# A change to a kernel

A Trainium2 kernel in raw Bass. Each change is traced through the code before it is run; then its result is given, and at the end why.

## The inputs

The reference program's inputs, by name, type and shape:

~~~text
x: float32 [1250, 1024]
src: int32 [20000]
dst: int32 [20000]
L0_gnn_rms_w: float32 [1024]
L0_gnn_W_down: float32 [1024, 256]
L0_gnn_Wl: float32 [256, 256]
L0_gnn_Wr: float32 [256, 256]
L0_gnn_att: float32 [4, 64]
L0_gnn_W_up: float32 [256, 1024]
L0_ffn_w_gate: float32 [352, 1024]
L0_ffn_w_up: float32 [352, 1024]
L0_ffn_w_down: float32 [1024, 352]
~~~

## The kernel

This version passes the check below. Parts that the changes do not touch are left out, as marked.

~~~python
from contextlib import ExitStack
import concourse.bass as bass
from concourse import mybir
N, IN, HID, H, D = 1250, 1024, 256, 4, 64
E, INTER, FP4 = 20000, 352, 16
P = 128
NB = 10
BN = N // NB
TILES = -(-E // P)
STEPS = TILES + NB - 1
PAIRS = STEPS // 2
PADDED = STEPS + 4
KC = IN // P
CH = 2 * BN
CHUNKS = N // CH
PARTS = 3
W2 = 2 * HID
GU = 2 * INTER
NQ = IN // FP4
NQH = INTER // FP4
EXT = 2 * H + 1
BIG = 1e30
FAR = 5000.0
RING = 4
SPLIT = 112
QCOLS = (P, P, INTER - 2 * P)
MAGIC = 1.5 * 2.0 ** 22
class Chain:
    def __init__(self, engine, semaphore):
        self.engine, self.semaphore, self.base, self.k = engine, semaphore, 0, 0
    def link(self, instruction):
        instruction.then_inc(self.semaphore, 1)
        self.k += 1
        self.engine.wait_ge(self.semaphore, self.base + self.k)
    def enter(self, index, each):
        self.before, self.each = self.base + self.k, each
        self.base, self.k = self.before + index * each, 0
    def leave(self, times):
        assert self.k == self.each, self.k
        self.base, self.k = self.before + times * self.each, 0
def gnn_ffn(nc, x, xT, src, dst, rms, w_down, w_lr, att, w_up, f_gu, f_down, out, xl_table, gu_table, dn_table):
    fp32, bf16, i32 = mybir.dt.float32, mybir.dt.bfloat16, mybir.dt.int32
    ALU, ACT, AX = mybir.AluOpType, mybir.ActivationFunctionType, mybir.AxisListType
    ctx = ExitStack()
    with ctx:
        def sb(name, shape, dt=fp32):
            return ctx.enter_context(nc.sbuf_tensor(name, shape, dt))
        def sem(name):
            return ctx.enter_context(nc.semaphore(name))
# ... lines 50 to 54 left out
            def take(self, *shape, parts=P):
                size = 1
                for n in shape:
                    size *= n
                view = arena[0:parts, self.at:self.at + size]
                self.at += size
                assert self.at <= STEPS * HID
                if len(shape) == 1:
                    return view
                names = "abcd"[:len(shape)]
                return view.rearrange(f"p ({' '.join(names)}) -> p {' '.join(names)}",
                                      **{c: n for c, n in zip(names[1:], shape[1:])})
# ... lines 67 to 83 left out
        q_out = c0.take(IN)
        q_turned = c0.take(KC, P)
        c1 = Cursor()
        gu_sb = c1.take(KC, GU)
        dn_sb = c1.take(3, IN)
        wu_sb = c1.take(2, IN)
        x1 = c1.take(NB, IN, parts=BN)
        attended = c1.take(HID, parts=BN)
        attendedT = c1.take(2, BN)
        f_y = c1.take(IN, parts=BN)
        f_v = c1.take(IN, parts=BN)
        f_w = c1.take(IN, parts=BN)
        f_m = c1.take(IN, parts=BN)
        f_q = c1.take(IN, parts=BN)
        xqT = c1.take(KC, BN)
        h_e = c1.take(INTER, parts=BN)
        h_s = c1.take(INTER, parts=BN)
        h_y = c1.take(INTER, parts=BN)
        h_v = c1.take(INTER, parts=BN)
        h_w = c1.take(INTER, parts=BN)
        h_m = c1.take(INTER, parts=BN)
        h_q = c1.take(INTER, parts=BN)
        hqT = c1.take(3, BN)
        f_out = c1.take(IN, parts=BN)
        merged = c1.take(NB, HID, parts=BN)
        xl_back = c1.take(NB, HID, parts=BN)
        xr_all = sb("xr_all", [P, NB * PARTS * HID // 2])
        xr_parts = xr_all[0:BN, :].bitcast(bf16).rearrange("p (b a f) -> p b a f", b=NB, a=PARTS)
        self_parts = sb("self_parts", [BN, NB, PARTS, H], bf16)
# ... lines 113 to 136 left out
        q_max = sb("q_max", [P, NQ])
        q_scale = sb("q_scale", [P, NQ])
        stats = sb("stats", [BN, 2, 6])
        mean_var = sb("mean_var", [BN, NB, 2])
        mv = sb("mv", [BN, 2])
        wait_taker = sb("wait_taker", [BN, 3])
        r_a = sb("r_a", [BN, NB])
        r_y = sb("r_y", [BN, NB])
        r_t = sb("r_t", [BN, NB])
        r_half = sb("r_half", [BN, NB])
        neg_mean = sb("neg_mean", [BN, NB])
        extras = xr_all[:, 0:STEPS * EXT].rearrange("p (s e) -> p s e", e=EXT)
        seg_last = sb("seg_last", [PAIRS, 256])
        node_ext = sb("node_ext", [BN, NB, EXT])
        psum = ctx.enter_context(nc.psum_tensor("psum", [P, 8, 512], fp32))
        bank = [psum[:, n, :] for n in range(8)]
# ... lines 153 to 183 left out
            sem(n) for n in ("edges_in", "params_in", "xT_in", "x_in", "lr_in", "att_in"))
        edges_blank, iotas_done, ones_done, idents_done = (
            sem(n) for n in ("edges_blank", "iotas_done", "ones_done", "idents_done"))
        dve_own, act_own, pool_own = sem("dve_own"), sem("act_own"), sem("pool_own")
        passed_ready, tile_no_ready, chosen_ready, step_edges_ready, tables_ready = (
            sem(n) for n in ("passed_ready", "tile_no_ready", "chosen_ready", "step_edges_ready", "tables_ready"))
        wd_ready, c_ready, c_copied, cw_ready, cw_copied = (
# ... lines 191 to 195 left out
        wq_in, wq_ready, wq_turned, wq_copied, wq_stored = (
            sem(n) for n in ("wq_in", "wq_ready", "wq_turned", "wq_copied", "wq_stored"))
        q_exact_in, q_exact = sem("q_exact_in"), sem("q_exact")
# ... lines 199 to 203 left out
        scores_ready, pairs_ready, pairs_copied, ends_ready, ends_turned, runs_ready, runs_turned, max_ready, max_turned = (
            sem(n) for n in ("scores_ready", "pairs_ready", "pairs_copied", "ends_ready", "ends_turned",
                             "runs_ready", "runs_turned", "max_ready", "max_turned"))
        shifted, exp_in, exp_done, sums_open, weighted_ready, step_summed = (
            sem(n) for n in ("shifted", "exp_in", "exp_done", "sums_open", "weighted_ready", "step_summed"))
        merged_ready, zeros_done = sem("merged_ready"), sem("zeros_done")
        weights_back, x_back = sem("weights_back"), sem("x_back")
        attended_ready, attended_turned, attended_copied, up_ready, x1_ready = (
            sem(n) for n in ("attended_ready", "attended_turned", "attended_copied", "up_ready", "x1_ready"))
        f_var_ready, f_power_ready, norm_in, normed, xq_ready, xq_turned, xq_copied = (
            sem(n) for n in ("f_var_ready", "f_power_ready", "norm_in", "normed", "xq_ready", "xq_turned", "xq_copied"))
        gu_ready, rounding_in, h_read, hq_ready, hq_turned, hq_copied, down_ready, out_ready, out_stored = (
            sem(n) for n in ("gu_ready", "rounding_in", "h_read", "hq_ready", "hq_turned", "hq_copied", "down_ready",
                             "out_ready", "out_stored"))
        block = ctx.enter_context(nc.Block())
        FP4_TILES = 6
        DN_TILES = 4
        def gu_rows(t):
            return P if t < 5 else GU - 5 * P
        WQ_STORES = FP4_TILES + 2 * DN_TILES
# ... lines 224 to 235 left out
        def _(sp):
            sp.wait_ge(edges_blank, 1)
            for t, edges in enumerate((src, dst)):
                full = E // P - P
                sp.dma_start(edge_i[:, t, 0, :], edges[0:P * P].rearrange("(p e) -> p e", p=P)).then_inc(edges_in, 16)
                sp.dma_start(edge_i[0:full, t, 1, :],
                             edges[P * P:(P + full) * P].rearrange("(p e) -> p e", p=full)).then_inc(edges_in, 16)
                sp.dma_start(edge_i[full:full + 1, t, 1, 0:E % P],
                             edges[(P + full) * P:E].rearrange("(p e) -> p e", p=1)).then_inc(edges_in, 16)
            sp.dma_start(wd_sb, w_down.rearrange("(c p) f -> p c f", p=P)).then_inc(params_in, 16)
            sp.dma_start(rms_sb[:, :], rms).then_inc(params_in, 16)
            sp.dma_start(xT_sb, xT.rearrange("(c p) n -> p c n", p=P)).then_inc(xT_in, 16)
            sp.dma_start(wlr_sb, w_lr.rearrange("(c p) f -> p c f", p=P)).then_inc(lr_in, 16)
            xv = x.rearrange("(b p) f -> p b f", p=BN)
            sp.dma_start(x_rows[0:SPLIT], xv[0:SPLIT]).then_inc(x_in, 16)
            sp.dma_start(x_rows[SPLIT:BN], xv[SPLIT:BN]).then_inc(x_in, 16)
            sp.dma_start(att_row[:, :], att.partition_broadcast(P)).then_inc(att_in, 16)
            dn_v = f_down.rearrange("(t j p) i -> t p j i", j=2, p=P)
            gu_t = gu_table.rearrange("(c p) n -> p c n", p=P)
            for t in range(FP4_TILES + DN_TILES):
                if t:
                    sp.wait_ge(q_exact_in, t)
                if t < FP4_TILES:
                    n = gu_rows(t)
                    sp.dma_start(q_in[0:n], f_gu[t * P:t * P + n, :]).then_inc(wq_in, 16)
                else:
                    sp.dma_start(q_in[:, 0:2 * INTER].rearrange("p (j i) -> p j i", j=2),
                                 dn_v[t - FP4_TILES]).then_inc(wq_in, 16)
                if t:
                    store_quantised(sp, t - 1, gu_t)
            store_quantised(sp, FP4_TILES + DN_TILES - 1, gu_t)
            sp.wait_ge(lr_scaled, 2 * NB)
            tv = xl_table.rearrange("(b p) f -> p b f", p=BN)
            sp.dma_start(tv[0:SPLIT], xl_sb[0:SPLIT, :, :]).then_inc(xl_stored, 16)
            sp.dma_start(tv[SPLIT:BN], xl_sb[SPLIT:BN, :, :]).then_inc(xl_stored, 16)
            sp.wait_ge(step_summed, PAIRS)
            sp.wait_ge(weighted_ready, PAIRS)
            sp.dma_start(xl_back[0:SPLIT], tv[0:SPLIT]).then_inc(xl_in, 16)
            sp.dma_start(xl_back[SPLIT:BN], tv[SPLIT:BN]).then_inc(xl_in, 16)
            sp.wait_ge(wq_stored, 16 * WQ_STORES)
            sp.dma_start(wu_sb, w_up.rearrange("(c p) f -> p c f", p=P)).then_inc(weights_back, 16)
            sp.dma_start(gu_sb, gu_table.rearrange("(c p) n -> p c n", p=P)).then_inc(weights_back, 16)
            sp.dma_start(dn_sb[:, 0:2, :], dn_table[0:2 * P].rearrange("(c p) n -> p c n", p=P)).then_inc(weights_back, 16)
            sp.dma_start(dn_sb[0:QCOLS[2], 2, :], dn_table[2 * P:INTER]).then_inc(weights_back, 16)
            sp.dma_start(x1[0:SPLIT], xv[0:SPLIT]).then_inc(x_back, 16)
            sp.dma_start(x1[SPLIT:BN], xv[SPLIT:BN]).then_inc(x_back, 16)
            with sp.Fori(0, NB) as b:
                sp.wait_ge(out_ready, b + 2)
                sp.dma_start(out[bass.ds(b * BN, SPLIT), :], f_out[0:SPLIT]).then_inc(out_stored, 16)
                sp.dma_start(out[bass.ds(b * BN + SPLIT, BN - SPLIT), :], f_out[SPLIT:BN]).then_inc(out_stored, 16)
            sp.wait_ge(out_stored, 32 * NB)
        @block.gpsimd
        def _(pool):
            nc.gpsimd.iota(count_i[:, :], pattern=[[1, STEPS]], base=0, channel_multiplier=0).then_inc(iotas_done, 1)
            nc.gpsimd.iota(part_i[:, :], pattern=[[P, 2]], base=0, channel_multiplier=1).then_inc(iotas_done, 1)
            nc.gpsimd.iota(slide_i[:, :], pattern=[[1, P + 3]], base=-1, channel_multiplier=-1).then_inc(iotas_done, 1)
            pool.wait_ge(var_ready, 2)
            nc.gpsimd.tensor_tensor(r_y[:, :], r_a[:, :], r_half[:, :], ALU.pow).then_inc(power_ready, 1)
            pool.wait_ge(xl_stored, 32)
            pool.wait_ge(tables_ready, 1)
            pool.wait_ge(split_done, CHUNKS)
            pool.wait_ge(wq_stored, 16 * WQ_STORES)
            for s in range(STEPS):
                if s >= RING:
                    pool.wait_ge(gathered_in[s % RING], 16 * (s // RING))
                nc.gpsimd.indirect_dma_start(
                    out=gathered[:, s, :], out_offset=None, in_=xl_table[:, :],
                    in_offset=bass.IndirectOffsetOnAxis(ap=idx[:, s:s + 1], axis=0),
                ).then_inc(gathered_in[s % RING], 16)
            with pool.Fori(0, NB) as b:
                pool.wait_ge(f_var_ready, b + 1)
                nc.gpsimd.tensor_tensor(r_y[:, 0:1], r_a[:, 0:1], r_half[:, 0:1], ALU.pow).then_inc(f_power_ready, 1)
        @block.scalar
        def _(act):
            def exact_below(v, w, t):
# ... lines 311 to 376 left out
            for n in range(3):
# ... lines 378 to 381 left out
                else:
                    nc.scalar.activation(seg_pair, bank[2][0:PAIRS, 0:2 * P], ACT.Copy).then_inc(pairs_copied, 1)
            act.wait_ge(exp_in, 1)
            nc.scalar.activation(extras[:, :, 0:H], score[:, :, :], ACT.Exp).then_inc(exp_done, 1)
            nc.scalar.activation(extras[:, :, H:2 * H], dst_self[:, :, :], ACT.Exp, scale=-1.0).then_inc(exp_done, 1)
            with act.Fori(0, NB) as b:
                act.wait_ge(attended_turned, b + 1)
                nc.scalar.activation(attendedT, bank[0][:, 0:2 * BN].rearrange("p (c n) -> p c n", c=2),
                                     ACT.Copy).then_inc(attended_copied, 1)
                act.wait_ge(norm_in, b + 1)
                nc.scalar.activation(f_y, x1[:, bass.ds(b, 1), :].rearrange("p a f -> p (a f)"), ACT.Identity,
                                     bias=r_t[:, 1:2], scale=r_y[:, 1:2]).then_inc(normed, 1)
                act.wait_ge(rounding_in, 2 * b + 1)
                nc.scalar.activation(f_w, f_v, ACT.Copy, scale=1.0 - 2.0 ** -24).then_inc(q_exact, 1)
                for half in range(2):
                    act.wait_ge(xq_turned, 2 * b + half + 1)
                    nc.scalar.activation(xqT[:, 4 * half:4 * half + 4, :],
                                         bank[1 + half][:, 0:4 * BN].rearrange("p (c n) -> p c n", c=4),
                                         ACT.Copy).then_inc(xq_copied, 1)
                act.wait_ge(gu_ready, b + 1)
                nc.scalar.activation(h_e, bank[5][0:BN, 0:INTER], ACT.Exp, scale=-1.0).then_inc(h_read, 1)
                act.wait_ge(rounding_in, 2 * b + 2)
                nc.scalar.activation(h_w, h_v, ACT.Copy, scale=1.0 - 2.0 ** -24).then_inc(q_exact, 1)
                act.wait_ge(hq_turned, b + 1)
                nc.scalar.activation(hqT[:, 0:2, :], bank[7][:, 0:2 * BN].rearrange("p (c n) -> p c n", c=2),
                                     ACT.Copy).then_inc(hq_copied, 1)
                nc.scalar.activation(hqT[0:QCOLS[2], 2, :], bank[7][0:QCOLS[2], 2 * BN:3 * BN],
                                     ACT.Copy).then_inc(hq_copied, 1)
        @block.vector
        def _(dve):
            own = Chain(dve, dve_own)
            link = own.link
            nc.vector.memset(edge_i[:, 0, :, :], 0)
            nc.vector.memset(edge_i[:, 1, :, :], 4000).then_inc(edges_blank, 1)
            nc.vector.memset(ones[:, :], 1.0).then_inc(ones_done, 1)
            nc.vector.memset(wait_taker[:, 0:1], 0.0).then_inc(centred_ready, 2)
            nc.vector.memset(wait_taker[:, 1:2], 0.0).then_inc(out_ready, 1)
            link(nc.vector.memset(r_half[:, :], -0.5))
            dve.wait_ge(iotas_done, 3)
            link(nc.vector.tensor_copy(count_row[:, :], count_i[:, :]))
# ... lines 422 to 457 left out
            dve.wait_ge(params_in, 32)
            nc.vector.tensor_tensor(wd_sb, wd_sb, rms_sb[:, :].unsqueeze(2).broadcast_to([P, KC, HID]),
                                    ALU.mult).then_inc(wd_ready, 1)
            def quantise(y, v, w, m, q, n, width, exact_at, done):
                blocks = width // FP4
                def b3(a):
                    return a.rearrange("p (g e) -> p g e", e=FP4)
                def per_block(a):
                    return a[0:n, 0:blocks].unsqueeze(2).broadcast_to([n, blocks, FP4])
                link(nc.vector.tensor_reduce(q_max[0:n, 0:blocks], b3(y), AX.X, ALU.max, apply_absolute_value=True))
                link(nc.vector.tensor_scalar(q_scale[0:n, 0:blocks], q_max[0:n, 0:blocks], 1.0 / 6.0, 1e-12, ALU.mult, ALU.max))
                link(nc.vector.reciprocal(q_max[0:n, 0:blocks], q_scale[0:n, 0:blocks]))
                nc.vector.tensor_tensor(b3(v), b3(y), per_block(q_max), ALU.mult).then_inc(exact_at[0], 1)
                dve.wait_ge(*exact_at)
                link(nc.vector.tensor_scalar(m.bitcast(i32), v.bitcast(i32), 0x7F800000, None, ALU.bitwise_and))
                link(nc.vector.tensor_scalar(m, m, 1.0, MAGIC, ALU.max, ALU.mult))
                dve.wait_ge(q_exact, done)
                link(nc.vector.tensor_scalar(w.bitcast(i32), w.bitcast(i32), 1, None, ALU.bitwise_or))
                link(nc.vector.tensor_tensor(w, w, m, ALU.add))
                link(nc.vector.tensor_tensor(w, w, m, ALU.subtract))
                return nc.vector.tensor_tensor(b3(q), b3(w), per_block(q_scale), ALU.mult)
            Q_LINKS = 8
            for t in range(FP4_TILES + DN_TILES):
# ... lines 481 to 483 left out
                if t:
                    dve.wait_ge(wq_turned, 2 * t)
                quantise(q_in[0:n, 0:w], q_v[0:n, 0:w], q_w[0:n, 0:w], q_m[0:n, 0:w], q_out[0:n, 0:w],
                         n, w, (q_exact_in, t + 1), t + 1).then_inc(wq_ready, 1)
            dve.wait_ge(x_in, 32)
            for b in range(NB):
                for half in range(2):
# ... lines 491 to 671 left out
            for n in range(NB // 2):
                done = nc.vector.tensor_tensor(merged[:, 2 * n:2 * n + 2, :], merged[:, 2 * n:2 * n + 2, :],
                                               bank[n][0:BN, :].rearrange("p (b f) -> p b f", b=2), ALU.add)
            done.then_inc(merged_ready, 1)
            dve.wait_ge(merged_ready, 1)
            dve.wait_ge(x_back, 32)
            F_LINKS = 3 + 4 + 4 + 2 * Q_LINKS
            with dve.Fori(0, NB) as b:
                own.enter(b, F_LINKS)
                one = bass.ds(b, 1)
                nc.vector.tensor_tensor(attended.rearrange("p (h d) -> p h d", h=H),
                                        merged[:, one, :].rearrange("p a (h d) -> p (a h) d", h=H),
                                        self_score[:, one, :].rearrange("p a h -> p (a h)").unsqueeze(2).broadcast_to([BN, H, D]),
                                        ALU.mult).then_inc(attended_ready, 1)
                for half in range(2):
                    dve.wait_ge(up_ready, 2 * b + half + 1)
                    row = x1[:, one, half * 512:half * 512 + 512].rearrange("p a f -> p (a f)")
                    nc.vector.tensor_tensor(row, row, bank[3 + half][0:BN, :], ALU.add).then_inc(x1_ready, 1)
                dve.wait_ge(x1_ready, 2 * b + 2)
                nc.vector.memset(wait_taker[:, 2:3], 0.0)
                for half in range(2):
                    link(nc.vector.bn_stats(stats[:, half, :],
                                            x1[:, one, half * 512:half * 512 + 512].rearrange("p a f -> p (a f)")))
                    nc.vector.memset(wait_taker[:, 2:3], 0.0)
                link(nc.vector.bn_aggr(mv[:, :], stats[:, :, :].rearrange("p a b -> p (a b)")))
                nc.vector.tensor_scalar(r_a[:, 0:1], mv[:, 1:2], 1e-5, None, ALU.add).then_inc(f_var_ready, 1)
                dve.wait_ge(f_power_ready, b + 1)
                link(nc.vector.tensor_tensor(r_t[:, 0:1], r_y[:, 0:1], r_y[:, 0:1], ALU.mult))
                link(nc.vector.tensor_tensor(r_t[:, 0:1], r_t[:, 0:1], r_a[:, 0:1], ALU.mult))
                link(nc.vector.tensor_scalar(r_t[:, 0:1], r_t[:, 0:1], -0.5, 1.5, ALU.mult, ALU.add))
                link(nc.vector.tensor_tensor(r_y[:, 1:2], r_y[:, 0:1], r_t[:, 0:1], ALU.mult))
                nc.vector.scalar_tensor_tensor(r_t[:, 1:2], mv[:, 0:1], -1.0, r_y[:, 1:2], ALU.mult,
                                               ALU.mult).then_inc(norm_in, 1)
                dve.wait_ge(normed, b + 1)
                quantise(f_y, f_v, f_w, f_m, f_q, BN, IN, (rounding_in, 2 * b + 1), FP4_TILES + DN_TILES + 2 * b + 1).then_inc(xq_ready, 1)
                dve.wait_ge(h_read, b + 1)
                link(nc.vector.tensor_scalar(h_e, h_e, 1.0, None, ALU.add))
                link(nc.vector.reciprocal(h_e, h_e))
                link(nc.vector.tensor_tensor(h_s, bank[5][0:BN, 0:INTER], h_e, ALU.mult))
                link(nc.vector.tensor_tensor(h_y, h_s, bank[6][0:BN, 0:INTER], ALU.mult))
                quantise(h_y, h_v, h_w, h_m, h_q, BN, INTER, (rounding_in, 2 * b + 2), FP4_TILES + DN_TILES + 2 * b + 2).then_inc(hq_ready, 1)
                for half in range(2):
                    dve.wait_ge(down_ready, 2 * b + half + 1)
                    done = nc.vector.tensor_tensor(f_out[:, half * 512:half * 512 + 512],
                                                   x1[:, one, half * 512:half * 512 + 512].rearrange("p a f -> p (a f)"),
                                                   bank[3 + half][0:BN, :], ALU.add)
                done.then_inc(out_ready, 1)
                dve.wait_ge(out_stored, 32 * (b + 1))
            own.leave(NB)
        @block.tensor
        def _(pe):
            mm = nc.tensor.matmul
# ... lines 724 to 796 left out
            def blocks_of(g):
                return [pe.value_load(block_i[0:1, bass.ds(2 * g + u, 1)], min_val=0, max_val=NB - 1) for u in range(2)]
# ... lines 799 to 852 left out
            def sum_step(g, slot, blocks):
                pe.wait_ge(weighted_ready, g + 1)
                for u in range(2):
                    mm(sum_at[0:BN, bass.ds(blocks[u] * HID, HID)], wide_onehot[:, slot, u, :],
                              weighted[:, slot, u * HID:(u + 1) * HID], start=False, stop=True, skip_group_check=True)
                    last = mm(bank[5][0:BN, bass.ds(blocks[u] * EXT, EXT)], wide_onehot[:, slot, u, :],
                              extras[:, bass.ds(2 * g + u, 1), :].rearrange("p a e -> p (a e)"),
                              start=False, stop=True, skip_group_check=True)
                last.then_inc(step_summed, 1)
            with pe.Fori(0, (PAIRS - 1) // 2) as i:
                for u in range(2):
                    g = 2 * i + u
                    sum_step(g, u, blocks_of(g))
            sum_step(PAIRS - 1, 0, blocks_of(PAIRS - 1))
            pe.wait_ge(weights_back, 64)
            with pe.Fori(0, NB) as b:
                pe.wait_ge(attended_ready, b + 1)
                for c in range(2):
                    last = nc.tensor.transpose(bank[0][:, c * BN:(c + 1) * BN], attended[:, c * P:(c + 1) * P],
                                               ident[0:BN, 0:BN])
                last.then_inc(attended_turned, 1)
                pe.wait_ge(attended_copied, b + 1)
                pe.wait_ge(out_ready, b + 1)
                for half in range(2):
                    for c in range(2):
                        last = mm(bank[3 + half][0:BN, :], attendedT[:, c, :], wu_sb[:, c, half * 512:half * 512 + 512],
                                  start=(c == 0), stop=(c == 1))
                    last.then_inc(up_ready, 1)
                pe.wait_ge(xq_ready, b + 1)
                for half in range(2):
                    for c in range(4):
                        k = 4 * half + c
                        last = nc.tensor.transpose(bank[1 + half][:, c * BN:(c + 1) * BN], f_q[:, k * P:(k + 1) * P],
                                                   ident[0:BN, 0:BN])
                    last.then_inc(xq_turned, 1)
                pe.wait_ge(xq_copied, 2 * b + 2)
                for k in range(KC):
                    for half in range(2):
                        last = mm(bank[5 + half][0:BN, 0:INTER], xqT[:, k, :], gu_sb[:, k, half * INTER:(half + 1) * INTER],
                                  start=(k == 0), stop=(k == KC - 1))
                last.then_inc(gu_ready, 1)
                pe.wait_ge(hq_ready, b + 1)
                for k in range(3):
                    last = nc.tensor.transpose(bank[7][0:QCOLS[k], k * BN:(k + 1) * BN], h_q[:, k * P:k * P + QCOLS[k]],
                                               ident[0:BN, 0:BN])
                last.then_inc(hq_turned, 1)
                pe.wait_ge(hq_copied, 2 * b + 2)
                pe.wait_ge(x1_ready, 2 * b + 2)
                for half in range(2):
                    for k in range(3):
                        last = mm(bank[3 + half][0:BN, :], hqT[0:QCOLS[k], k, :], dn_sb[0:QCOLS[k], k, half * 512:half * 512 + 512],
                                  start=(k == 0), stop=(k == 2))
                    last.then_inc(down_ready, 1)
def kernel(x, src, dst, L0_gnn_rms_w, L0_gnn_W_down, L0_gnn_Wl, L0_gnn_Wr, L0_gnn_att, L0_gnn_W_up,
           L0_ffn_w_gate, L0_ffn_w_up, L0_ffn_w_down):
    import numpy as np
    import concourse.bacc as bacc
# ... lines 910 to 926 left out
    args = [nc.dram_tensor(name, a.shape, mybir.dt.from_np(a.dtype), kind="ExternalInput").ap()
            for name, a in arrays.items()]
    fp32 = mybir.dt.float32
    out = nc.dram_tensor("out", (N, IN), fp32, kind="ExternalOutput").ap()
    xl_table = nc.dram_tensor("xl_table", (N, HID), fp32, kind="Internal").ap()
    gu_table = nc.dram_tensor("gu_table", (IN, GU), fp32, kind="Internal").ap()
    dn_table = nc.dram_tensor("dn_table", (INTER, IN), fp32, kind="Internal").ap()
# ... lines 934 to 937 left out
~~~

## The check

Each version is built for the chip and then run in the instruction-level simulator with its race detector on. The run must end, and the outputs must be finite and agree with the reference within bounds. A version can fail by a data race, a semaphore race, a deadlock, NaN or inf, wrong values, a read of memory that it has not written, or a refusal by the build. The simulator fills memory that was never written with NaN and refuses most reads of bytes that still belong to an earlier tile. The race detector takes semaphore waits and drains, with what follows from them, as order. Queue order serves between TensorE's matmuls and transposes, except in the row-tile case below; on another engine it does not order a compute instruction's write after an earlier compute instruction's read, whatever the distance. It also counts as data races, when nothing orders them, two engines on one PSUM bank and 32-partition quadrant, reads included; two matmuls from different row tiles of one tiling mode into one bank and quadrant; and two Pool instructions in which different Q7 cores both read or both write the same 16 partitions, the cores being counted from each operand's start partition. A wait on an engine's compute instruction covers its earlier compute instructions. Most reads of SBUF or PSUM bytes last written under another tensor's name are refused, padding included.

## Change 1, to the kernel above

~~~diff
--- before.py
+++ after.py
@@ -22,6 +22,8 @@
 BIG = 1e30
 FAR = 5000.0
 RING = 4
+UP_BANKS = ((3, 4), (1, 2))
+DOWN_BANKS = (0, 3)
 SPLIT = 112
 QCOLS = (P, P, INTER - 2 * P)
 MAGIC = 1.5 * 2.0 ** 22
@@ -84,12 +86,14 @@
         q_out = c0.take(IN)
         q_turned = c0.take(KC, P)
         c1 = Cursor()
+        xl_back = c1.take(NB, HID, parts=BN)
         gu_sb = c1.take(KC, GU)
         dn_sb = c1.take(3, IN)
         wu_sb = c1.take(2, IN)
         x1 = c1.take(NB, IN, parts=BN)
-        attended = c1.take(HID, parts=BN)
-        attendedT = c1.take(2, BN)
+        BACK_STEPS = -(-c1.at // HID)
+        merged = c1.take(NB, HID, parts=BN)
+        attendedT = c1.take(2, 2, BN)
         f_y = c1.take(IN, parts=BN)
         f_v = c1.take(IN, parts=BN)
         f_w = c1.take(IN, parts=BN)
@@ -104,9 +108,6 @@
         h_m = c1.take(INTER, parts=BN)
         h_q = c1.take(INTER, parts=BN)
         hqT = c1.take(3, BN)
-        f_out = c1.take(IN, parts=BN)
-        merged = c1.take(NB, HID, parts=BN)
-        xl_back = c1.take(NB, HID, parts=BN)
         xr_all = sb("xr_all", [P, NB * PARTS * HID // 2])
         xr_parts = xr_all[0:BN, :].bitcast(bf16).rearrange("p (b a f) -> p b a f", b=NB, a=PARTS)
         self_parts = sb("self_parts", [BN, NB, PARTS, H], bf16)
@@ -145,6 +146,7 @@
         r_t = sb("r_t", [BN, NB])
         r_half = sb("r_half", [BN, NB])
         neg_mean = sb("neg_mean", [BN, NB])
+        shift = neg_mean
         extras = xr_all[:, 0:STEPS * EXT].rearrange("p (s e) -> p s e", e=EXT)
         seg_last = sb("seg_last", [PAIRS, 256])
         node_ext = sb("node_ext", [BN, NB, EXT])
@@ -184,7 +186,7 @@
             sem(n) for n in ("edges_in", "params_in", "xT_in", "x_in", "lr_in", "att_in"))
         edges_blank, iotas_done, ones_done, idents_done = (
             sem(n) for n in ("edges_blank", "iotas_done", "ones_done", "idents_done"))
-        dve_own, act_own, pool_own = sem("dve_own"), sem("act_own"), sem("pool_own")
+        dve_own = sem("dve_own")
         passed_ready, tile_no_ready, chosen_ready, step_edges_ready, tables_ready = (
             sem(n) for n in ("passed_ready", "tile_no_ready", "chosen_ready", "step_edges_ready", "tables_ready"))
         wd_ready, c_ready, c_copied, cw_ready, cw_copied = (
@@ -204,17 +206,19 @@
         scores_ready, pairs_ready, pairs_copied, ends_ready, ends_turned, runs_ready, runs_turned, max_ready, max_turned = (
             sem(n) for n in ("scores_ready", "pairs_ready", "pairs_copied", "ends_ready", "ends_turned",
                              "runs_ready", "runs_turned", "max_ready", "max_turned"))
-        shifted, exp_in, exp_done, sums_open, weighted_ready, step_summed = (
-            sem(n) for n in ("shifted", "exp_in", "exp_done", "sums_open", "weighted_ready", "step_summed"))
+        shifted, exp_in, exp_done, weighted_ready, step_summed = (
+            sem(n) for n in ("shifted", "exp_in", "exp_done", "weighted_ready", "step_summed"))
         merged_ready, zeros_done = sem("merged_ready"), sem("zeros_done")
         weights_back, x_back = sem("weights_back"), sem("x_back")
-        attended_ready, attended_turned, attended_copied, up_ready, x1_ready = (
-            sem(n) for n in ("attended_ready", "attended_turned", "attended_copied", "up_ready", "x1_ready"))
-        f_var_ready, f_power_ready, norm_in, normed, xq_ready, xq_turned, xq_copied = (
-            sem(n) for n in ("f_var_ready", "f_power_ready", "norm_in", "normed", "xq_ready", "xq_turned", "xq_copied"))
-        gu_ready, rounding_in, h_read, hq_ready, hq_turned, hq_copied, down_ready, out_ready, out_stored = (
-            sem(n) for n in ("gu_ready", "rounding_in", "h_read", "hq_ready", "hq_turned", "hq_copied", "down_ready",
-                             "out_ready", "out_stored"))
+        attended_turned, attended_copied, up_ready, x1_ready = (
+            sem(n) for n in ("attended_turned", "attended_copied", "up_ready", "x1_ready"))
+        f_var_ready, f_power_ready, norm_in, normed, x_rounding_in, x_exact, xq_ready, xq_turned, xq_copied = (
+            sem(n) for n in ("f_var_ready", "f_power_ready", "norm_in", "normed", "x_rounding_in", "x_exact", "xq_ready",
+                             "xq_turned", "xq_copied"))
+        gu_ready, gate_read, gu_used, h_rounding_in, h_exact, hq_ready, hq_turned, hq_copied = (
+            sem(n) for n in ("gu_ready", "gate_read", "gu_used", "h_rounding_in", "h_exact", "hq_ready", "hq_turned",
+                             "hq_copied"))
+        down_ready, out_ready, out_stored = sem("down_ready"), sem("out_ready"), sem("out_stored")
         block = ctx.enter_context(nc.Block())
         FP4_TILES = 6
         DN_TILES = 4
@@ -268,21 +272,21 @@
             tv = xl_table.rearrange("(b p) f -> p b f", p=BN)
             sp.dma_start(tv[0:SPLIT], xl_sb[0:SPLIT, :, :]).then_inc(xl_stored, 16)
             sp.dma_start(tv[SPLIT:BN], xl_sb[SPLIT:BN, :, :]).then_inc(xl_stored, 16)
-            sp.wait_ge(step_summed, PAIRS)
-            sp.wait_ge(weighted_ready, PAIRS)
+            sp.wait_ge(weighted_ready, BACK_STEPS // 2)
             sp.dma_start(xl_back[0:SPLIT], tv[0:SPLIT]).then_inc(xl_in, 16)
             sp.dma_start(xl_back[SPLIT:BN], tv[SPLIT:BN]).then_inc(xl_in, 16)
+            sp.dma_start(x1[0:SPLIT], xv[0:SPLIT]).then_inc(x_back, 16)
+            sp.dma_start(x1[SPLIT:BN], xv[SPLIT:BN]).then_inc(x_back, 16)
+            sp.dma_start(wu_sb, w_up.rearrange("(c p) f -> p c f", p=P)).then_inc(weights_back, 16)
             sp.wait_ge(wq_stored, 16 * WQ_STORES)
-            sp.dma_start(wu_sb, w_up.rearrange("(c p) f -> p c f", p=P)).then_inc(weights_back, 16)
             sp.dma_start(gu_sb, gu_table.rearrange("(c p) n -> p c n", p=P)).then_inc(weights_back, 16)
             sp.dma_start(dn_sb[:, 0:2, :], dn_table[0:2 * P].rearrange("(c p) n -> p c n", p=P)).then_inc(weights_back, 16)
             sp.dma_start(dn_sb[0:QCOLS[2], 2, :], dn_table[2 * P:INTER]).then_inc(weights_back, 16)
-            sp.dma_start(x1[0:SPLIT], xv[0:SPLIT]).then_inc(x_back, 16)
-            sp.dma_start(x1[SPLIT:BN], xv[SPLIT:BN]).then_inc(x_back, 16)
             with sp.Fori(0, NB) as b:
-                sp.wait_ge(out_ready, b + 2)
-                sp.dma_start(out[bass.ds(b * BN, SPLIT), :], f_out[0:SPLIT]).then_inc(out_stored, 16)
-                sp.dma_start(out[bass.ds(b * BN + SPLIT, BN - SPLIT), :], f_out[SPLIT:BN]).then_inc(out_stored, 16)
+                sp.wait_ge(out_ready, b + 1)
+                one = x1[:, bass.ds(b, 1), :].rearrange("p a f -> p (a f)")
+                sp.dma_start(out[bass.ds(b * BN, SPLIT), :], one[0:SPLIT]).then_inc(out_stored, 16)
+                sp.dma_start(out[bass.ds(b * BN + SPLIT, BN - SPLIT), :], one[SPLIT:BN]).then_inc(out_stored, 16)
             sp.wait_ge(out_stored, 32 * NB)
         @block.gpsimd
         def _(pool):
@@ -302,9 +306,8 @@
                     out=gathered[:, s, :], out_offset=None, in_=xl_table[:, :],
                     in_offset=bass.IndirectOffsetOnAxis(ap=idx[:, s:s + 1], axis=0),
                 ).then_inc(gathered_in[s % RING], 16)
-            with pool.Fori(0, NB) as b:
-                pool.wait_ge(f_var_ready, b + 1)
-                nc.gpsimd.tensor_tensor(r_y[:, 0:1], r_a[:, 0:1], r_half[:, 0:1], ALU.pow).then_inc(f_power_ready, 1)
+            pool.wait_ge(f_var_ready, 1)
+            nc.gpsimd.tensor_tensor(r_y[:, :], r_a[:, :], r_half[:, :], ALU.pow).then_inc(f_power_ready, 1)
         @block.scalar
         def _(act):
             def exact_below(v, w, t):
@@ -384,29 +387,71 @@
             act.wait_ge(exp_in, 1)
             nc.scalar.activation(extras[:, :, 0:H], score[:, :, :], ACT.Exp).then_inc(exp_done, 1)
             nc.scalar.activation(extras[:, :, H:2 * H], dst_self[:, :, :], ACT.Exp, scale=-1.0).then_inc(exp_done, 1)
-            with act.Fori(0, NB) as b:
+            def attended_out(b, slot):
                 act.wait_ge(attended_turned, b + 1)
-                nc.scalar.activation(attendedT, bank[0][:, 0:2 * BN].rearrange("p (c n) -> p c n", c=2),
+                if not isinstance(b, int):
+                    act.wait_ge(up_ready, 2 * b - 2)
+                nc.scalar.activation(attendedT[:, slot, :, :],
+                                     bank[(0, 7)[slot]][:, 0:2 * BN].rearrange("p (c n) -> p c n", c=2),
                                      ACT.Copy).then_inc(attended_copied, 1)
-                act.wait_ge(norm_in, b + 1)
+            attended_out(0, 0)
+            attended_out(1, 1)
+            with act.Fori(0, NB // 2 - 1) as i:
+                attended_out(2 * i + 2, 0)
+                attended_out(2 * i + 3, 1)
+            def normalise(b):
                 nc.scalar.activation(f_y, x1[:, bass.ds(b, 1), :].rearrange("p a f -> p (a f)"), ACT.Identity,
-                                     bias=r_t[:, 1:2], scale=r_y[:, 1:2]).then_inc(normed, 1)
-                act.wait_ge(rounding_in, 2 * b + 1)
-                nc.scalar.activation(f_w, f_v, ACT.Copy, scale=1.0 - 2.0 ** -24).then_inc(q_exact, 1)
+                                     bias=shift[:, bass.ds(b, 1)], scale=r_y[:, bass.ds(b, 1)]).then_inc(normed, 1)
+            def below_x(b):
+                act.wait_ge(x_rounding_in, b + 1)
+                nc.scalar.activation(f_w, f_v, ACT.Copy, scale=1.0 - 2.0 ** -24).then_inc(x_exact, 1)
+            def xqT_out(b):
                 for half in range(2):
                     act.wait_ge(xq_turned, 2 * b + half + 1)
                     nc.scalar.activation(xqT[:, 4 * half:4 * half + 4, :],
                                          bank[1 + half][:, 0:4 * BN].rearrange("p (c n) -> p c n", c=4),
                                          ACT.Copy).then_inc(xq_copied, 1)
+            def gate_exp(b):
                 act.wait_ge(gu_ready, b + 1)
-                nc.scalar.activation(h_e, bank[5][0:BN, 0:INTER], ACT.Exp, scale=-1.0).then_inc(h_read, 1)
-                act.wait_ge(rounding_in, 2 * b + 2)
-                nc.scalar.activation(h_w, h_v, ACT.Copy, scale=1.0 - 2.0 ** -24).then_inc(q_exact, 1)
+                nc.scalar.activation(h_e, bank[5][0:BN, 0:INTER], ACT.Exp, scale=-1.0).then_inc(gate_read, 1)
+            def below_h(b):
+                act.wait_ge(h_rounding_in, b + 1)
+                nc.scalar.activation(h_w, h_v, ACT.Copy, scale=1.0 - 2.0 ** -24).then_inc(h_exact, 1)
+            def hqT_out(b):
                 act.wait_ge(hq_turned, b + 1)
                 nc.scalar.activation(hqT[:, 0:2, :], bank[7][:, 0:2 * BN].rearrange("p (c n) -> p c n", c=2),
                                      ACT.Copy).then_inc(hq_copied, 1)
                 nc.scalar.activation(hqT[0:QCOLS[2], 2, :], bank[7][0:QCOLS[2], 2 * BN:3 * BN],
                                      ACT.Copy).then_inc(hq_copied, 1)
+            act.wait_ge(norm_in, 2)
+            normalise(0)
+            below_x(0)
+            normalise(1)
+            xqT_out(0)
+            below_x(1)
+            normalise(2)
+            gate_exp(0)
+            xqT_out(1)
+            below_h(0)
+            with act.Fori(0, NB - 3) as i:
+                b = i + 1
+                below_x(b + 1)
+                normalise(b + 2)
+                gate_exp(b)
+                hqT_out(b - 1)
+                xqT_out(b + 1)
+                below_h(b)
+            b = NB - 2
+            below_x(b + 1)
+            gate_exp(b)
+            hqT_out(b - 1)
+            xqT_out(b + 1)
+            below_h(b)
+            b = NB - 1
+            gate_exp(b)
+            hqT_out(b - 1)
+            below_h(b)
+            hqT_out(b)
         @block.vector
         def _(dve):
             own = Chain(dve, dve_own)
@@ -415,7 +460,6 @@
             nc.vector.memset(edge_i[:, 1, :, :], 4000).then_inc(edges_blank, 1)
             nc.vector.memset(ones[:, :], 1.0).then_inc(ones_done, 1)
             nc.vector.memset(wait_taker[:, 0:1], 0.0).then_inc(centred_ready, 2)
-            nc.vector.memset(wait_taker[:, 1:2], 0.0).then_inc(out_ready, 1)
             link(nc.vector.memset(r_half[:, :], -0.5))
             dve.wait_ge(iotas_done, 3)
             link(nc.vector.tensor_copy(count_row[:, :], count_i[:, :]))
@@ -458,7 +502,7 @@
             dve.wait_ge(params_in, 32)
             nc.vector.tensor_tensor(wd_sb, wd_sb, rms_sb[:, :].unsqueeze(2).broadcast_to([P, KC, HID]),
                                     ALU.mult).then_inc(wd_ready, 1)
-            def quantise(y, v, w, m, q, n, width, exact_at, done):
+            def quantise(y, v, w, m, q, n, width, rounding, exact, count):
                 blocks = width // FP4
                 def b3(a):
                     return a.rearrange("p (g e) -> p g e", e=FP4)
@@ -467,11 +511,11 @@
                 link(nc.vector.tensor_reduce(q_max[0:n, 0:blocks], b3(y), AX.X, ALU.max, apply_absolute_value=True))
                 link(nc.vector.tensor_scalar(q_scale[0:n, 0:blocks], q_max[0:n, 0:blocks], 1.0 / 6.0, 1e-12, ALU.mult, ALU.max))
                 link(nc.vector.reciprocal(q_max[0:n, 0:blocks], q_scale[0:n, 0:blocks]))
-                nc.vector.tensor_tensor(b3(v), b3(y), per_block(q_max), ALU.mult).then_inc(exact_at[0], 1)
-                dve.wait_ge(*exact_at)
+                nc.vector.tensor_tensor(b3(v), b3(y), per_block(q_max), ALU.mult).then_inc(rounding, 1)
+                dve.wait_ge(rounding, count)
                 link(nc.vector.tensor_scalar(m.bitcast(i32), v.bitcast(i32), 0x7F800000, None, ALU.bitwise_and))
                 link(nc.vector.tensor_scalar(m, m, 1.0, MAGIC, ALU.max, ALU.mult))
-                dve.wait_ge(q_exact, done)
+                dve.wait_ge(exact, count)
                 link(nc.vector.tensor_scalar(w.bitcast(i32), w.bitcast(i32), 1, None, ALU.bitwise_or))
                 link(nc.vector.tensor_tensor(w, w, m, ALU.add))
                 link(nc.vector.tensor_tensor(w, w, m, ALU.subtract))
@@ -484,7 +528,7 @@
                 if t:
                     dve.wait_ge(wq_turned, 2 * t)
                 quantise(q_in[0:n, 0:w], q_v[0:n, 0:w], q_w[0:n, 0:w], q_m[0:n, 0:w], q_out[0:n, 0:w],
-                         n, w, (q_exact_in, t + 1), t + 1).then_inc(wq_ready, 1)
+                         n, w, q_exact_in, q_exact, t + 1).then_inc(wq_ready, 1)
             dve.wait_ge(x_in, 32)
             for b in range(NB):
                 for half in range(2):
@@ -672,52 +716,73 @@
             for n in range(NB // 2):
                 done = nc.vector.tensor_tensor(merged[:, 2 * n:2 * n + 2, :], merged[:, 2 * n:2 * n + 2, :],
                                                bank[n][0:BN, :].rearrange("p (b f) -> p b f", b=2), ALU.add)
-            done.then_inc(merged_ready, 1)
-            dve.wait_ge(merged_ready, 1)
+            link(done)
+            nc.vector.tensor_tensor(merged.rearrange("p b (h d) -> p (b h) d", h=H),
+                                    merged.rearrange("p b (h d) -> p (b h) d", h=H),
+                                    self_score[:, :, :].rearrange("p b h -> p (b h)").unsqueeze(2).broadcast_to([BN, NB * H, D]),
+                                    ALU.mult).then_inc(merged_ready, 1)
             dve.wait_ge(x_back, 32)
-            F_LINKS = 3 + 4 + 4 + 2 * Q_LINKS
-            with dve.Fori(0, NB) as b:
-                own.enter(b, F_LINKS)
-                one = bass.ds(b, 1)
-                nc.vector.tensor_tensor(attended.rearrange("p (h d) -> p h d", h=H),
-                                        merged[:, one, :].rearrange("p a (h d) -> p (a h) d", h=H),
-                                        self_score[:, one, :].rearrange("p a h -> p (a h)").unsqueeze(2).broadcast_to([BN, H, D]),
-                                        ALU.mult).then_inc(attended_ready, 1)
-                for half in range(2):
-                    dve.wait_ge(up_ready, 2 * b + half + 1)
-                    row = x1[:, one, half * 512:half * 512 + 512].rearrange("p a f -> p (a f)")
-                    nc.vector.tensor_tensor(row, row, bank[3 + half][0:BN, :], ALU.add).then_inc(x1_ready, 1)
-                dve.wait_ge(x1_ready, 2 * b + 2)
-                nc.vector.memset(wait_taker[:, 2:3], 0.0)
-                for half in range(2):
-                    link(nc.vector.bn_stats(stats[:, half, :],
-                                            x1[:, one, half * 512:half * 512 + 512].rearrange("p a f -> p (a f)")))
+            with dve.Fori(0, NB // 2) as i:
+                own.enter(i, 4 * 2)
+                for u in range(2):
+                    b = 2 * i + u
+                    one = bass.ds(b, 1)
+                    for half in range(2):
+                        dve.wait_ge(up_ready, 2 * b + half + 1)
+                        row = x1[:, one, half * 512:half * 512 + 512].rearrange("p a f -> p (a f)")
+                        nc.vector.tensor_tensor(row, row, bank[UP_BANKS[u][half]][0:BN, :], ALU.add).then_inc(x1_ready, 1)
+                    dve.wait_ge(x1_ready, 2 * b + 2)
                     nc.vector.memset(wait_taker[:, 2:3], 0.0)
-                link(nc.vector.bn_aggr(mv[:, :], stats[:, :, :].rearrange("p a b -> p (a b)")))
-                nc.vector.tensor_scalar(r_a[:, 0:1], mv[:, 1:2], 1e-5, None, ALU.add).then_inc(f_var_ready, 1)
-                dve.wait_ge(f_power_ready, b + 1)
-                link(nc.vector.tensor_tensor(r_t[:, 0:1], r_y[:, 0:1], r_y[:, 0:1], ALU.mult))
-                link(nc.vector.tensor_tensor(r_t[:, 0:1], r_t[:, 0:1], r_a[:, 0:1], ALU.mult))
-                link(nc.vector.tensor_scalar(r_t[:, 0:1], r_t[:, 0:1], -0.5, 1.5, ALU.mult, ALU.add))
-                link(nc.vector.tensor_tensor(r_y[:, 1:2], r_y[:, 0:1], r_t[:, 0:1], ALU.mult))
-                nc.vector.scalar_tensor_tensor(r_t[:, 1:2], mv[:, 0:1], -1.0, r_y[:, 1:2], ALU.mult,
-                                               ALU.mult).then_inc(norm_in, 1)
+                    for half in range(2):
+                        link(nc.vector.bn_stats(stats[:, half, :],
+                                                x1[:, one, half * 512:half * 512 + 512].rearrange("p a f -> p (a f)")))
+                        nc.vector.memset(wait_taker[:, 2:3], 0.0)
+                    link(nc.vector.bn_aggr(mv[:, :], stats[:, :, :].rearrange("p a b -> p (a b)")))
+                    link(nc.vector.tensor_copy(mean_var[:, one, :].rearrange("p a b -> p (a b)"), mv[:, :]))
+            own.leave(NB // 2)
+            nc.vector.tensor_scalar(r_a[:, :], mean_var[:, :, 1], 1e-5, None, ALU.add).then_inc(f_var_ready, 1)
+            dve.wait_ge(f_power_ready, 1)
+            link(nc.vector.tensor_tensor(r_t[:, :], r_y[:, :], r_y[:, :], ALU.mult))
+            link(nc.vector.tensor_tensor(r_t[:, :], r_t[:, :], r_a[:, :], ALU.mult))
+            link(nc.vector.tensor_scalar(r_t[:, :], r_t[:, :], -0.5, 1.5, ALU.mult, ALU.add))
+            nc.vector.tensor_tensor(r_y[:, :], r_y[:, :], r_t[:, :], ALU.mult).then_inc(norm_in, 1)
+            dve.wait_ge(norm_in, 1)
+            nc.vector.scalar_tensor_tensor(shift[:, :], mean_var[:, :, 0], -1.0, r_y[:, :], ALU.mult,
+                                           ALU.mult).then_inc(norm_in, 1)
+            def quantise_x(b):
                 dve.wait_ge(normed, b + 1)
-                quantise(f_y, f_v, f_w, f_m, f_q, BN, IN, (rounding_in, 2 * b + 1), FP4_TILES + DN_TILES + 2 * b + 1).then_inc(xq_ready, 1)
-                dve.wait_ge(h_read, b + 1)
+                if not isinstance(b, int) or b:
+                    dve.wait_ge(xq_turned, 2 * b)
+                quantise(f_y, f_v, f_w, f_m, f_q, BN, IN, x_rounding_in, x_exact, b + 1).then_inc(xq_ready, 1)
+            def hidden(b):
+                dve.wait_ge(gate_read, b + 1)
                 link(nc.vector.tensor_scalar(h_e, h_e, 1.0, None, ALU.add))
                 link(nc.vector.reciprocal(h_e, h_e))
                 link(nc.vector.tensor_tensor(h_s, bank[5][0:BN, 0:INTER], h_e, ALU.mult))
-                link(nc.vector.tensor_tensor(h_y, h_s, bank[6][0:BN, 0:INTER], ALU.mult))
-                quantise(h_y, h_v, h_w, h_m, h_q, BN, INTER, (rounding_in, 2 * b + 2), FP4_TILES + DN_TILES + 2 * b + 2).then_inc(hq_ready, 1)
+                nc.vector.tensor_tensor(h_y, h_s, bank[6][0:BN, 0:INTER], ALU.mult).then_inc(gu_used, 1)
+                dve.wait_ge(gu_used, b + 1)
+                if not isinstance(b, int) or b:
+                    dve.wait_ge(hq_turned, b)
+                quantise(h_y, h_v, h_w, h_m, h_q, BN, INTER, h_rounding_in, h_exact, b + 1).then_inc(hq_ready, 1)
+            def second_residual(b):
                 for half in range(2):
                     dve.wait_ge(down_ready, 2 * b + half + 1)
-                    done = nc.vector.tensor_tensor(f_out[:, half * 512:half * 512 + 512],
-                                                   x1[:, one, half * 512:half * 512 + 512].rearrange("p a f -> p (a f)"),
-                                                   bank[3 + half][0:BN, :], ALU.add)
+                    row = x1[:, bass.ds(b, 1), half * 512:half * 512 + 512].rearrange("p a f -> p (a f)")
+                    done = nc.vector.tensor_tensor(row, row, bank[DOWN_BANKS[half]][0:BN, :], ALU.add)
                 done.then_inc(out_ready, 1)
-                dve.wait_ge(out_stored, 32 * (b + 1))
-            own.leave(NB)
+            quantise_x(0)
+            quantise_x(1)
+            hidden(0)
+            with dve.Fori(0, NB - 2) as i:
+                own.enter(i, 2 * Q_LINKS + 3)
+                b = i + 1
+                quantise_x(b + 1)
+                hidden(b)
+                second_residual(b - 1)
+            own.leave(NB - 2)
+            hidden(NB - 1)
+            second_residual(NB - 2)
+            second_residual(NB - 1)
         @block.tensor
         def _(pe):
             mm = nc.tensor.matmul
@@ -864,20 +929,39 @@
                     g = 2 * i + u
                     sum_step(g, u, blocks_of(g))
             sum_step(PAIRS - 1, 0, blocks_of(PAIRS - 1))
-            pe.wait_ge(weights_back, 64)
-            with pe.Fori(0, NB) as b:
-                pe.wait_ge(attended_ready, b + 1)
+            def turn_attended(b, slot):
                 for c in range(2):
-                    last = nc.tensor.transpose(bank[0][:, c * BN:(c + 1) * BN], attended[:, c * P:(c + 1) * P],
+                    last = nc.tensor.transpose(bank[(0, 7)[slot]][:, c * BN:(c + 1) * BN],
+                                               merged[:, bass.ds(b, 1), c * P:(c + 1) * P].rearrange("p a f -> p (a f)"),
                                                ident[0:BN, 0:BN])
                 last.then_inc(attended_turned, 1)
+            def project_up(b, slot):
                 pe.wait_ge(attended_copied, b + 1)
-                pe.wait_ge(out_ready, b + 1)
+                if not isinstance(b, int):
+                    pe.wait_ge(x1_ready, 2 * b - 2)
                 for half in range(2):
                     for c in range(2):
-                        last = mm(bank[3 + half][0:BN, :], attendedT[:, c, :], wu_sb[:, c, half * 512:half * 512 + 512],
-                                  start=(c == 0), stop=(c == 1))
+                        last = mm(bank[UP_BANKS[slot][half]][0:BN, :], attendedT[:, slot, c, :],
+                                  wu_sb[:, c, half * 512:half * 512 + 512], start=(c == 0), stop=(c == 1))
                     last.then_inc(up_ready, 1)
+            pe.wait_ge(merged_ready, 1)
+            pe.wait_ge(weights_back, 16)
+            turn_attended(0, 0)
+            turn_attended(1, 1)
+            project_up(0, 0)
+            turn_attended(2, 0)
+            project_up(1, 1)
+            with pe.Fori(0, NB // 2 - 2) as i:
+                turn_attended(2 * i + 3, 1)
+                project_up(2 * i + 2, 0)
+                turn_attended(2 * i + 4, 0)
+                project_up(2 * i + 3, 1)
+            turn_attended(NB - 1, 1)
+            pe.wait_ge(x1_ready, 2 * (NB - 3))
+            project_up(NB - 2, 0)
+            pe.wait_ge(x1_ready, 2 * (NB - 2))
+            project_up(NB - 1, 1)
+            def turn_xq(b):
                 pe.wait_ge(xq_ready, b + 1)
                 for half in range(2):
                     for c in range(4):
@@ -885,24 +969,46 @@
                         last = nc.tensor.transpose(bank[1 + half][:, c * BN:(c + 1) * BN], f_q[:, k * P:(k + 1) * P],
                                                    ident[0:BN, 0:BN])
                     last.then_inc(xq_turned, 1)
+            def gate_up(b):
                 pe.wait_ge(xq_copied, 2 * b + 2)
+                if not isinstance(b, int) or b:
+                    pe.wait_ge(gu_used, b)
                 for k in range(KC):
                     for half in range(2):
                         last = mm(bank[5 + half][0:BN, 0:INTER], xqT[:, k, :], gu_sb[:, k, half * INTER:(half + 1) * INTER],
                                   start=(k == 0), stop=(k == KC - 1))
                 last.then_inc(gu_ready, 1)
+            def turn_hq(b):
                 pe.wait_ge(hq_ready, b + 1)
                 for k in range(3):
                     last = nc.tensor.transpose(bank[7][0:QCOLS[k], k * BN:(k + 1) * BN], h_q[:, k * P:k * P + QCOLS[k]],
                                                ident[0:BN, 0:BN])
                 last.then_inc(hq_turned, 1)
+            def down(b):
                 pe.wait_ge(hq_copied, 2 * b + 2)
-                pe.wait_ge(x1_ready, 2 * b + 2)
+                if not isinstance(b, int) or b:
+                    pe.wait_ge(out_ready, b)
                 for half in range(2):
                     for k in range(3):
-                        last = mm(bank[3 + half][0:BN, :], hqT[0:QCOLS[k], k, :], dn_sb[0:QCOLS[k], k, half * 512:half * 512 + 512],
-                                  start=(k == 0), stop=(k == 2))
+                        last = mm(bank[DOWN_BANKS[half]][0:BN, :], hqT[0:QCOLS[k], k, :],
+                                  dn_sb[0:QCOLS[k], k, half * 512:half * 512 + 512], start=(k == 0), stop=(k == 2))
                     last.then_inc(down_ready, 1)
+            pe.wait_ge(x1_ready, 2 * NB)
+            pe.wait_ge(weights_back, 64)
+            turn_xq(0)
+            gate_up(0)
+            turn_xq(1)
+            with pe.Fori(0, NB - 2) as i:
+                b = i + 1
+                gate_up(b)
+                turn_hq(b - 1)
+                turn_xq(b + 1)
+                down(b - 1)
+            gate_up(NB - 1)
+            turn_hq(NB - 2)
+            down(NB - 2)
+            turn_hq(NB - 1)
+            down(NB - 1)
 def kernel(x, src, dst, L0_gnn_rms_w, L0_gnn_W_down, L0_gnn_Wl, L0_gnn_Wr, L0_gnn_att, L0_gnn_W_up,
            L0_ffn_w_gate, L0_ffn_w_up, L0_ffn_w_down):
     import numpy as np
~~~

### Trace

1. Hunks in order.
 - Constants: `UP_BANKS`, `DOWN_BANKS`.
 - Arena: `xl_back` goes first, `merged` moves before `attendedT`, which gains two slots. `attended` and `f_out` go; `BACK_STEPS` is new.
 - `shift` becomes a name for `neg_mean`.
 - Semaphores: separate ones for x and h rounding; `gu_used`, `gate_read` are new; `sums_open`, `attended_ready` go.
 - SP: reloads start after `weighted_ready >= BACK_STEPS // 2`; order is now xl, x, wu, wait, gu, dn, dn; outputs leave from `x1`.
 - Pool: one `pow` over all blocks.
 - ACT: `attended_out`, then a pipelined FFN.
 - DVE: `merged` scaled at once, a loop for the first residual, batched norm, pipelined FFN.
 - PE: up-projection over two slots, `pe.wait_ge(weights_back, 16)`, then the pipelined FFN with wait 64.

2. Are the early reloads clear of gathered rows? Sizes: `xl_back` 2560, `gu_sb` 8*704 = 5632, `dn_sb` 3072, `wu_sb` 2048, `x1` 10240, total 23552. Divided by HID 256 this is exactly 92 steps. The SP wait is for 46 pairs, which is steps 0..91 if `weigh_source` is the last reader of `gathered`. The body of `weigh_source` is left out. The quantiser's buffers in this arena were finished before the gathers, which wait `wq_stored`. The sizes match to the word.

3. `merged` now lies at words 23552..26112, steps 92..101. Its first write is in left-out lines, so whether that write follows pair 50 cannot be read off. The printed additions of `bank[n]` need all the sums. Nothing printed shows a fault here.

4. Up-projection, PE side. Bank 0 or 7 is rewritten by `turn_attended(b)`. For b = 2 it follows `project_up(0)`, which waited `attended_copied >= 1`; for b = 3 it follows `project_up(1)`, which waited 2; for b = 9 it follows `project_up(7)`. Each ACT read of that bank is done. `project_up(b)` waits `x1_ready >= 2b-2`, so blocks 0..b-2 have left the banks. The last two wait 14 for b = 8 and 16 for b = 9, the same formula. ACT rewrites an `attendedT` slot after `up_ready >= 2b-2`, which is block b-2's matmuls. These close.

5. What does the early PE wait cover? SP issues:
 `sp.dma_start(wu_sb, ...).then_inc(weights_back, 16)`
 `sp.wait_ge(wq_stored, 16 * WQ_STORES)`
 `sp.dma_start(gu_sb, ...).then_inc(weights_back, 16)`
 and two `dn_sb` loads with the same increment. Between the first and second there is no wait on `weights_back`. The `wq_stored` wait is already met: Pool waited for the same count before its first gather, and SP has since seen 46 weighted pairs. So all four DMAs can be in flight together on one semaphore, whose final value is 64.
 PE then does `pe.wait_ge(weights_back, 16)` and, after two turns and `attended_copied`, reads `wu_sb` in `project_up(0, 0)`.

6. Can 16 be reached without `wu_sb` landed? The Trainium skill's DMA page says a DMA's increment of 16 arrives as up to 16 separate increments from engines that finish independently, and on HWDGE the unused ones are written at once. It warns that two DMAs in flight on one semaphore can meet a wait before the first has landed. Here, for example, 12 from wu and 4 from gu make 16. The same page says completion is not first-in first-out per issuing engine. Could another wait close it? `merged_ready` comes from DVE, whose chain covers `xl_in`, a different DMA. `x_back` is waited by DVE only, and is also another DMA. Neither says that wu landed. The later wait for 64 comes after all the up-projections. The suspicion stands: the wait for 16 can be met by different increments, on any schedule by construction.

7. The old code waited 64 of 64 here. Of the other shared semaphores in the new code, `xl_in` and `x_back` are filled by two DMAs each, with `x_back` waited at its full 32. `out_stored` is waited only at its total 320. So `weights_back` at 16 is the one partial wait added.

8. FFN waits. At b = 1 PE runs `gate_up(1)`, `turn_hq(0)`, `turn_xq(2)`, `down(0)`; DVE runs `quantise_x(2)`, `hidden(1)`, `second_residual(0)`; ACT runs `below_x(2)`, `normalise(3)`, `gate_exp(1)`, `hqT_out(0)`, `xqT_out(2)`, `below_h(1)`. `quantise_x(2)` waits `xq_turned >= 4`, from `turn_xq(1)` before the loop. `gate_up(1)` waits `xq_copied >= 4` and `gu_used >= 1`, both from before the loop. `hidden(1)` waits `hq_turned >= 1`, from `turn_hq(0)`. `down(0)` waits `hq_copied >= 2`. No cycle arises. In the last trip, b = 8, ACT's fixed tail handles `below_x(9)`, and `normalise(9)` ran at b = 7.

9. Reuse in the FFN: `f_y` is rewritten after `x_rounding_in` shows both reads done. `xqT` is rewritten after `gu_ready`. Banks 5 and 6 wait `gu_used`. Banks 0 and 3 wait `out_ready >= b`. Bank 7 is rewritten by `turn_hq` after `down` waited for its copies. Links per trip: 8 + 8 + 3 = 19, equal to `2 * Q_LINKS + 3`. In the first-residual loop there are 2*(2+1+1) = 8, equal to `4 * 2`.

10. Norm: `norm_in` is incremented by DVE to 1, waited there, then raised to 2, and ACT waits 2. The increments are ordered. `mean_var` is filled by linked copies, and `r_half` was set in full at the start, so the Pool operands are written.

11. Weighing: the pipelined FFN closes on its printed waits. The arena part closes by exact size, with part of its evidence unprinted. The partial wait on `weights_back` does not close, and holds whatever the timing; the unordered reads of `wu_sb` are its consequence. The forecast is a semaphore race at `pe.wait_ge(weights_back, 16)`, met before the FFN, with a data race as the less likely first report.

Verdict before the run: it fails with a semaphore race (chance of passing: 7 in 100).

### Result

The version was refused by the build.

~~~text
AssertionError: a register-held lhsT / LDWEIGHTS address is not supported with float32 operands
  line 1040, in kernel: gnn_ffn(nc, *args, out, xl_table, gu_table, dn_table)
  line 786, in gnn_ffn: @block.tensor
  line 955, in _: turn_attended(2 * i + 3, 1)
  line 934, in turn_attended: last = nc.tensor.transpose(bank[(0, 7)[slot]][:, c * BN:(c + 1) * BN],
~~~

## Trying a fix

The message refuses a register-held stationary address with float32 operands, at `turn_attended(2 * i + 3, 1)`. The change dropped `attended`, a fixed buffer, and transposes `merged[:, bass.ds(b, 1), ...]` directly; inside `pe.Fori` the loop register holds `b`, and fp32 `merged` is the stationary side. The integer calls built. A repair must give constant addresses: a Python loop of three trips does so without bringing back the copy. `project_up` then gets integers, so its `x1_ready` wait must apply from block 2. The other printed stationary operands have constant addresses. Step 6's fault would come next: `weights_back` at 16 can mix increments of `wu_sb` and `gu_sb`. A semaphore of its own for `wu_sb` keeps the early start; the other three loads total 48.

~~~diff
--- before.py
+++ after.py
@@ -210,5 +210,5 @@
             sem(n) for n in ("shifted", "exp_in", "exp_done", "weighted_ready", "step_summed"))
         merged_ready, zeros_done = sem("merged_ready"), sem("zeros_done")
-        weights_back, x_back = sem("weights_back"), sem("x_back")
+        weights_back, x_back, wu_back = sem("weights_back"), sem("x_back"), sem("wu_back")
         attended_turned, attended_copied, up_ready, x1_ready = (
             sem(n) for n in ("attended_turned", "attended_copied", "up_ready", "x1_ready"))
@@ -278,5 +278,5 @@
             sp.dma_start(x1[0:SPLIT], xv[0:SPLIT]).then_inc(x_back, 16)
             sp.dma_start(x1[SPLIT:BN], xv[SPLIT:BN]).then_inc(x_back, 16)
-            sp.dma_start(wu_sb, w_up.rearrange("(c p) f -> p c f", p=P)).then_inc(weights_back, 16)
+            sp.dma_start(wu_sb, w_up.rearrange("(c p) f -> p c f", p=P)).then_inc(wu_back, 16)
             sp.wait_ge(wq_stored, 16 * WQ_STORES)
             sp.dma_start(gu_sb, gu_table.rearrange("(c p) n -> p c n", p=P)).then_inc(weights_back, 16)
@@ -938,5 +938,5 @@
             def project_up(b, slot):
                 pe.wait_ge(attended_copied, b + 1)
-                if not isinstance(b, int):
+                if b > 1:
                     pe.wait_ge(x1_ready, 2 * b - 2)
                 for half in range(2):
@@ -946,5 +946,5 @@
                     last.then_inc(up_ready, 1)
             pe.wait_ge(merged_ready, 1)
-            pe.wait_ge(weights_back, 16)
+            pe.wait_ge(wu_back, 16)
             turn_attended(0, 0)
             turn_attended(1, 1)
@@ -952,5 +952,5 @@
             turn_attended(2, 0)
             project_up(1, 1)
-            with pe.Fori(0, NB // 2 - 2) as i:
+            for i in range(NB // 2 - 2):
                 turn_attended(2 * i + 3, 1)
                 project_up(2 * i + 2, 0)
@@ -995,5 +995,5 @@
                     last.then_inc(down_ready, 1)
             pe.wait_ge(x1_ready, 2 * NB)
-            pe.wait_ge(weights_back, 64)
+            pe.wait_ge(weights_back, 48)
             turn_xq(0)
             gate_up(0)
~~~

All transposes of `merged` now have constant addresses, and blocks 2 to 9 keep their waits on `x1_ready`; the last two repeat theirs harmlessly. `wu_back` has one DMA, and `weights_back` is waited only at its full 48. One more semaphore and an unrolled loop should fit. The remaining risk is the first write of `merged` in left-out lines, now over gathered steps 92 to 101, or another fault that the build refusal hid. A pass is likely. Chance of passing: 77 in 100.

The patched version passed the check.

The run confirms that the patched version passes the check; it was not run on a chip. The patch cures the fault: constant addresses replace register-held ones, and blocks 2 to 9 keep their `x1_ready` waits. It gives up the rolled PE loop, not the overlap of the up-projection with the later weight loads. That a semaphore race "would come next" is not shown, since no run tested the constant addresses without the `wu_back` hunks.

## Why change 1 failed

The deciding rule comes from the build's message; the Trainium skill's TensorE page explains why it reaches a transpose. That page writes a transpose as `out = in.T @ identity` and a matmul as `lhsT.T @ rhs`, so the transpose's input takes the place of `lhsT`. Before the change that input was `attended[:, c * P:(c + 1) * P]`, a static address, and only the Vector multiply read `merged[:, one, :]` through the register.

On a chip. The build refuses this version, so no program exists and nothing reaches a chip.

The trace in hindsight. No step examined the operand that was refused. Step 1 lists the up-projection "over two slots" without noting that the transpose's input moved from `attended` to `merged[:, bass.ds(b, 1), ...]`. Step 4 checked the order of bank and slot reuse, and so assumed the new operand legal. The printed code held a clue: `attendedT`, `xqT[:, k, :]`, `hqT` and `wide_onehot[:, slot, u, :]` are all static, and `sum_step` puts registers only in the output and in the moving `extras`.

Steps 5 and 6 argue that `pe.wait_ge(weights_back, 16)` can be met by parts of several DMAs. The Trainium skill's DMA page supports that. The later increments are ordered neither after this wait nor after those of the `wu_sb` load, so the race rests on missing order and not on timing; a mixed count itself is possible, not certain. The build stopped before this could be run. The patched version removes the partial wait: `wu_sb` increments `wu_back`, and `weights_back` is waited at 48 for its three loads. Step 11 forecast this race and named no refusal by the build, so the verdict had the failure right and its kind wrong.

To carry over. When a change feeds a float32 TensorE transpose or a matmul's `lhsT` from a tensor indexed by a loop register, check that the address is static; here the build refused the register-held one, while register-held outputs, moving operands and Vector operands stand in the passing kernel.
